# A change to a kernel

A Trainium2 kernel in raw Bass. Each change is traced through the code before it is run; then its result is given, and at the end why.

## The inputs

From the reference program:

~~~python
kernel_name = 'mk_audio_tower_d2_tok_audfeat1024_r4_a8d014'
~~~

The reference program's inputs, by name, type and shape:

~~~text
x: float32 [64, 32, 125]
L0_tok_W: float32 [256, 512]
L0_attn_W_qkv: float32 [256, 4096]
L0_attn_W_out: float32 [2048, 256]
L0_ffn_router_w: float32 [256, 8]
L0_ffn_w1: float32 [8, 256, 704]
L0_ffn_v1: float32 [8, 256, 704]
L0_ffn_w2: float32 [8, 704, 256]
L0_ffn_bias: float32 [256]
L1_attn_w_attn: float32 [256, 768]
L1_attn_b_attn: float32 [768]
L1_attn_la_attn: float32 [256, 16]
L1_attn_lb_attn: float32 [16, 768]
L1_attn_w_proj: float32 [256, 256]
L1_attn_b_proj: float32 [256]
L1_attn_la_proj: float32 [256, 16]
L1_attn_lb_proj: float32 [16, 256]
L1_attn_kv_scale: float32 []
L1_attn_kv_zero_point: float32 []
L1_ffn_W1: float32 [1024, 256]
L1_ffn_b1: float32 [1024]
L1_ffn_W2: float32 [256, 1024]
L1_ffn_b2: float32 [256]
~~~

## The kernel

This version passes the check below. Parts that the changes do not touch are left out, as marked.

~~~python
from contextlib import ExitStack
import concourse.bass as bass
from concourse import mybir
F32 = mybir.dt.float32
BF16 = mybir.dt.bfloat16
I32 = mybir.dt.int32
U32 = mybir.dt.uint32
ALU = mybir.AluOpType
ACT = mybir.ActivationFunctionType
AX = mybir.AxisListType
RMAX = bass.bass_isa.ReduceOp.max
P = 128
B, S, D = 64, 15, 256
T = B * S
NC = 2
TC = T // NC
GRP = 4 * S
NG = T // GRP
GC = NG // NC
GP = 64
NT = T // 120
DK = D // P
KT_TOK = 512 // P
NPAIR = 8
HD0 = 64
NE, F = 8, 704
WE_COLS = DK * 2 * F + 6 * D
W2_AT = DK * 2 * F
EPS = 1e-5
MAGIC = 1.5 * 2.0 ** 23
TOPK = 2
NH1, HD1 = 16, 16
NU = NT // 2
LORA, LORA_SCALE = 16, 2.0
H1 = 1024
HM = H1 // P
NSLOT = (TOPK * T) // P + NE - 1
FH = F // 2
TT = 120
LOGITS_LESS, CHOSEN = 2, 12
def build(nc, a, out, stop=9):
    ctx = ExitStack()
    with ctx:
        def sb(name, shape, dt=F32):
            return ctx.enter_context(nc.sbuf_tensor(name, shape, dt))
        def sem(name):
            return ctx.enter_context(nc.semaphore(name))
        ps = ctx.enter_context(nc.psum_tensor("ps", [P, 8, 512], F32))
        h = sb("h", [P, DK, T])
        hn_flat = sb("hn", [P, DK * NG * GP])
        hn = hn_flat[:, :].rearrange("p (k g t) -> p k g t", k=DK, g=NG)
        hn_dense = hn_flat[:, 0:DK * T].rearrange("p (k t) -> p k t", k=DK)
        ident = sb("ident", [P, P])
        mean_w = sb("mean_w", [P, P])
        eps = sb("eps", [P, 1])
        rstd = sb("rstd", [TT, NC, 4])
        probe = sb("probe", [1, 12])
        experts = sb("experts", [P, NE, WE_COLS])
        arena = sb("arena", [P, 12352])
        def cut(n0, n):
            return arena[:, n0:n0 + n]
        QT_AT, KT_AT, PT_AT, V_AT, OT_AT, S_AT = 0, 1920, 2880, 3840, 5888, 7808
        MASK_AT, WQKV_AT, WOUT_AT = 9856, 10816, 11840
        xp = cut(0, 3840).rearrange("p (c k t) -> p c k t", c=NC, k=KT_TOK)
        w_tok = cut(S_AT, 1024).rearrange("p (k d) -> p k d", k=KT_TOK)
        pe_sb = sb("pe_sb", [P, DK, S])
        ln_xc = cut(V_AT, 1920).rearrange("p (c k t) -> p c k t", c=NC, k=DK)
        ln_sq = cut(V_AT + 1920, 1920).rearrange("p (c k t) -> p c k t", c=NC, k=DK)
        qT = cut(QT_AT, 1920).rearrange("p (g h q) -> p g h q", g=NG, h=2)
        kB = cut(KT_AT, 960).rearrange("p (g r k) -> p g r k", g=GC, r=2)
        pT = cut(PT_AT, 960).rearrange("p (g q) -> p g q", g=GC)
        vB = cut(V_AT, 2048).rearrange("p (g d) -> p g d", g=NG)
        oT = cut(OT_AT, 1920).rearrange("p (h t) -> p h t", h=2)
        sc = cut(S_AT, 2048).rearrange("p (c g r k) -> p c g r k", c=NC, g=GC, r=2)
        mask0 = cut(MASK_AT, 960).rearrange("p (n r k) -> p n r k", n=NPAIR, r=2)
        w_qkv = cut(WQKV_AT, 1024).rearrange("p (k n) -> p k n", k=DK)
        w_out = cut(WOUT_AT, 512).rearrange("p (h n) -> p h n", h=2)
        stat0 = sb("stat0", [P, NC, 3, GC * 2])
        xs = nc.dram_tensor("xs", (NSLOT * P, D), F32, kind="Internal").ap()
        ys = nc.dram_tensor("ys", (NSLOT * P, D), F32, kind="Internal").ap()
        hn_rows = cut(0, 2048).rearrange("p (t d) -> p t d", t=NT)
        x_in_sb = cut(2048, 512).rearrange("p (b d) -> p b d", b=2)
        x_T = cut(2560, 512).rearrange("p (b k s) -> p b k s", b=2, k=DK)
        hid = cut(3072, 2 * F).rearrange("p (b f) -> p b f", b=2)
        hid_T = cut(4480, 1536).rearrange("p (b f s) -> p b f s", b=2, f=6)
        y_sb = cut(6016, 512).rearrange("p (b d) -> p b d", b=2)
        y_got = cut(6528, 4096).rearrange("p (n t d) -> p n t d", n=TOPK, t=NT)
        cmp_a = cut(10624, 512).rearrange("p (t e j) -> p t e j", t=NT, e=NE)
        cmp_b = cut(11136, 512).rearrange("p (t e j) -> p t e j", t=NT, e=NE)
        def small(n0, n, rows=TT):
            return arena[0:rows, 6528 + n0:6528 + n0 + n]
        top = small(0, 8)
        prob = small(8, 64).rearrange("p (t e) -> p t e", t=NT)
        norm = small(72, 16).rearrange("p (n t) -> p n t", n=2)
        rank = small(88, 64).rearrange("p (t e) -> p t e", t=NT)
        chosen = small(152, 72).rearrange("p (t e) -> p t e", e=NE)
        pick = small(224, 128).rearrange("p (n t e) -> p n t e", n=TOPK, t=NT)
        n_tiles = small(352, 8)
        ends_by = small(360, 64).rearrange("p (e j) -> p e j", e=NE)
        ends = small(424, 8)
        begins = small(432, 8)
        slot = small(440, 64).rearrange("p (t e) -> p t e", t=NT)
        picked = small(504, 256).rearrange("p (w n t e) -> p w n t e", w=2, n=TOPK, t=NT)
# ... lines 104 to 111 left out
        before = route_const[:, 0:TT]
# ... lines 113 to 125 left out
        def lay(n0, n):
            return wide[:, n0:n0 + n]
# ... lines 128 to 152 left out
        wtok_in, pe_in, ident_in, mask0_in = sem("wtok_in"), sem("pe_in"), sem("ident_in"), sem("mask0_in")
        wqkv_in, wout_in, expert_in = sem("wqkv_in"), sem("wout_in"), sem("expert_in")
        out_done = sem("out_done")
        ones_set, hn_zeroed, blocks_zeroed = sem("ones_set"), sem("hn_zeroed"), sem("blocks_zeroed")
        keys_zeroed = sem("keys_zeroed")
        tok_done, h_added = sem("tok_done"), sem("h_added")
        ln_mean, ln_xc_set, ln_sq_set = sem("ln_mean"), sem("ln_xc_set"), sem("ln_sq_set")
        ln_var, ln_sd_set, ln_rs_set, hn_set = sem("ln_var"), sem("ln_sd_set"), sem("ln_rs_set"), sem("hn_set")
        ln_spread = sem("ln_spread")
        qk_done, qk_copied, v_done = sem("qk_done"), sem("qk_copied"), sem("v_done")
        v_copied = [sem("v_copied0"), sem("v_copied1")]
        s_done, s_masked, s_max, s_less = sem("s_done"), sem("s_masked"), sem("s_max"), sem("s_less")
        exp_done, sum_done, rec_done, prob_set = sem("exp_done"), sem("sum_done"), sem("rec_done"), sem("prob_set")
        t_done, pt_copied, pv_done, ot_copied = sem("t_done"), sem("pt_copied"), sem("pv_done"), sem("ot_copied")
        wo_done = sem("wo_done")
        xs_zero_set, xs_zeroed, route_in = sem("xs_zero_set"), sem("xs_zeroed"), sem("route_in")
        logits_done, rows_turned, rows_copied = sem("logits_done"), sem("rows_turned"), sem("rows_copied")
        route_step, route_exp, count_done = sem("route_step"), sem("route_exp"), sem("count_done")
        slots_set, gates_set, experts_set, scattered = sem("slots_set"), sem("gates_set"), sem("experts_set"), sem("scattered")
        x_loaded, y_stored = ([sem(f"{name}{b}") for b in range(2)] for name in ("x_loaded", "y_stored"))
        x_turned, x_copied = sem("x_turned"), sem("x_copied")
        up_done, gelu_done, hid_set = sem("up_done"), sem("gelu_done"), sem("hid_set")
        hid_turned, hidT_a, hidT_b = sem("hid_turned"), sem("hidT_a"), sem("hidT_b")
        down_done, y_copied = sem("down_done"), sem("y_copied")
        got = [sem(f"got{t}") for t in range(NT)]
        att1_in, small1_in, bv_in, ffn1_in = sem("att1_in"), sem("small1_in"), sem("bv_in"), sem("ffn1_in")
        lora_done, lora_added, pads_zeroed, lay_zeroed = sem("lora_done"), sem("lora_added"), sem("pads_zeroed"), sem("lay_zeroed")
        late_zeroed = sem("late_zeroed")
        proj1_done, qk1_copied, k1_step, k1_set = (
            sem("proj1_done"), sem("qk1_copied"), sem("k1_step"), sem("k1_set"))
        v1_done, v1_biased, v1_step, v1_copied = sem("v1_done"), sem("v1_biased"), sem("v1_step"), sem("v1_copied")
        inv_set = sem("inv_set")
        s1_done, s1_masked, s1_max, s1_less = sem("s1_done"), sem("s1_masked"), sem("s1_max"), sem("s1_less")
        s1_less_pool = sem("s1_less_pool")
        exp1_done, sum1_done, rec1_done, prob1_set = sem("exp1_done"), sem("sum1_done"), sem("rec1_done"), sem("prob1_set")
        t1_done, pt1_copied, pv1_done, ot1_copied = sem("t1_done"), sem("pt1_copied"), sem("pv1_done"), sem("ot1_copied")
        out1_done, h_att1 = sem("out1_done"), sem("h_att1")
        w_max, w_all, w_step, w_rounded, w_q_set = sem("w_max"), sem("w_all"), sem("w_step"), sem("w_rounded"), sem("w_q_set")
        x_range, x_all, x_step, x_rounded, x_q_set = sem("x_range"), sem("x_all"), sem("x_step"), sem("x_rounded"), sem("x_q_set")
        up1_done, hid1_set = sem("up1_done"), sem("hid1_set")
        hid_range, hid_all, hid_step, hid_rounded, hid_q_set = (
            sem("hid_range"), sem("hid_all"), sem("hid_step"), sem("hid_rounded"), sem("hid_q_set"))
        down1_done, h_biased, final = sem("down1_done"), sem("h_biased"), sem("final")
        y_first, y_mixed, y_turned, h_moe = sem("y_first"), sem("y_mixed"), sem("y_turned"), sem("h_moe")
        def less1(u):
            return (s1_less_pool, u) if u in (1, 2) else (s1_less, 1 if u == 0 else 2)
        def bank(b, n=TC):
            return ps[:, b, 0:n]
        def ln_pe(pe, l, c, wait_h):
            wait_h(pe, c)
            if l == 0 and c == 0:
                pe.wait_ge(ones_set, 3)
            for k in range(DK):
                mm = pe.matmul(bank(4 + c), mean_w[:, :], h[:, k, c * TC:(c + 1) * TC],
                               start=(k == 0), stop=(k == DK - 1))
            mm.then_inc(ln_mean, 1)
        def ln_pe_var(pe, l, c):
            pe.wait_ge(ln_sq_set, 2 * l + c + 1)
            for t in range(4):
                for k in range(DK):
                    mm = pe.matmul(ps[0:TT, 6 + c, t:t + 1], ln_sq[:, c, k, t * TT:(t + 1) * TT], mean_w[:, 0:1],
                                   start=(k == 0), stop=(k == DK - 1))
            mm.then_inc(ln_var, 1)
        def ln_pe_spread(pe, l, c):
            if l == 0 and c == 0:
                pe.wait_ge(ident_in, 16)
            pe.wait_ge(ln_rs_set, 2 * l + c + 1)
            for t in range(4):
                mm = pe.matmul(ps[:, 6 + c, t * TT:(t + 1) * TT], rstd[:, c, t:t + 1].broadcast_to([TT, P]),
                               ident[0:TT, 0:TT], start=True, stop=True)
            mm.then_inc(ln_spread, 1)
        def ln_dve_center(dve, l, c, wait_h):
            wait_h(dve, c)
            dve.wait_ge(ln_mean, 2 * l + c + 1)
            dve.tensor_tensor(ln_xc[:, c, :, :], h[:, :, c * TC:(c + 1) * TC],
                              bank(4 + c).unsqueeze(1).broadcast_to([P, DK, TC]), ALU.subtract).then_inc(ln_xc_set, 1)
        def ln_dve_invert(dve, l, c):
            dve.wait_ge(ln_sd_set, 2 * l + c + 1)
            dve.reciprocal(rstd[:, c, :], rstd[:, c, :]).then_inc(ln_rs_set, 1)
        def ln_dve_scale(dve, l, c):
            dve.wait_ge(ln_spread, 2 * l + c + 1)
            if l == 0 and c == 0:
                dve.wait_ge(hn_zeroed, 1)
            for k in range(DK):
                norm_out = (hn_dense[:, k, c * TC:(c + 1) * TC].rearrange("p (g t) -> p g t", g=GC) if l % 2
                            else hn[:, k, c * GC:(c + 1) * GC, 0:GRP])
                i = dve.tensor_tensor(norm_out,
                                      ln_xc[:, c, k, :].rearrange("p (g t) -> p g t", g=GC),
                                      bank(6 + c).rearrange("p (g t) -> p g t", g=GC), ALU.mult)
            i.then_inc(hn_set, 1)
        def ln_act_square(act, l, c):
            act.wait_ge(ln_xc_set, 2 * l + c + 1)
            act.activation(ln_sq[:, c, :, :], ln_xc[:, c, :, :], ACT.Square).then_inc(ln_sq_set, 1)
        def ln_act_sqrt(act, l, c):
            act.wait_ge(ln_var, 2 * l + c + 1)
            act.activation(rstd[:, c, :], ps[0:TT, 6 + c, 0:4], ACT.Sqrt, bias=eps[0:TT, 0:1]).then_inc(ln_sd_set, 1)
        def added(n, m):
            return DK * NC + DK * n + m + 1
        def h_after_tok(eng, c):
            eng.wait_ge(h_added, DK * (c + 1))
        def h_after_att0(eng, c):
            eng.wait_ge(h_added, added(2 * (NPAIR - 1) + c, DK - 1))
        def h_after_moe(eng, c):
            eng.wait_ge(h_moe, DK * (c + 1))
        def h_after_att1(eng, c):
            eng.wait_ge(h_att1, DK * (c + 1))
        tables = iter(range(12))
        def load_table(act, function):
            n = next(tables)
            act.activation(probe[:, n:n + 1], eps[0:1, :], function)
        block = ctx.enter_context(nc.Block())
        @block.sync
        def _(sp):
            sp.dma_start(w_tok, a["w_tok"]).then_inc(wtok_in, 16)
            for c in range(NC):
                sp.dma_start(xp[:, c, :, :], a["x_patches"][:, c, :, :]).then_inc(x_in[c], 16)
            sp.dma_start(pe_sb[:, :, :], a["pos_enc"]).then_inc(pe_in, 16)
            sp.dma_start(w_qkv, a["w_qkv"][0]).then_inc(wqkv_in, 16)
            sp.dma_start(ident[:, :], a["identity"]).then_inc(ident_in, 16)
            sp.dma_start(mask0[0:120], a["mask0"]).then_inc(mask0_in, 16)
            sp.dma_start(w_out, a["w_out"][0]).then_inc(wout_in, 16)
            sp.dma_start(router[:, :, :], a["router"]).then_inc(route_in, 16)
            sp.dma_start(route_const[:, :], a["route_const"]).then_inc(route_in, 16)
            sp.dma_start(moe_bias[:, :], a["moe_bias"]).then_inc(route_in, 16)
            sp.wait_ge(xs_zero_set, 1)
            sp.dma_start(xs.rearrange("(n p) d -> p n d", p=P),
                         experts[:, NE - 1, 0:D].unsqueeze(1).broadcast_to([P, NSLOT, D])).then_inc(xs_zeroed, 16)
            sp.dma_start(experts[:, 0, :], a["experts"][0]).then_inc(expert_in, 16)
            def next_out_weights(i):
                sp.wait_ge(wo_done, 4 * i)
                sp.dma_start(w_out, a["w_out"][i]).then_inc(wout_in, 16)
            def next_weights(i):
                sp.wait_ge(qk_done, 6 * i)
                sp.dma_start(w_qkv, a["w_qkv"][i]).then_inc(wqkv_in, 16)
            next_weights(1)
            sp.wait_ge(xs_zeroed, 16)
            sp.dma_start(experts[:, 1, :], a["experts"][1]).then_inc(expert_in, 16)
            with sp.Fori(2, NPAIR) as i:
                sp.wait_ge(qk_done, 6 * i)
                sp.dma_start(w_qkv, a["w_qkv"][i]).then_inc(wqkv_in, 16)
                sp.wait_ge(wo_done, 4 * i - 4)
                sp.dma_start(w_out, a["w_out"][i - 1]).then_inc(wout_in, 16)
                sp.dma_start(experts[:, i, :], a["experts"][i]).then_inc(expert_in, 16)
            next_out_weights(NPAIR - 1)
            sp.wait_ge(expert_in, 16 * NE)
            sp.wait_ge(gates_set, 1)
            sp.wait_ge(scattered, 16 * TOPK * NT)
            sp.dma_start(w_att, a["w_att"]).then_inc(att1_in, 16)
            sp.dma_start(cut(0, 512), a["w_proj"]).then_inc(att1_in, 16)
            sp.dma_start(arena[0:LORA, 512:2048], a["lora"]).then_inc(att1_in, 16)
            sp.dma_start(small1, a["small1"]).then_inc(small1_in, 16)
            def load_rows(t, b):
                sp.dma_start(x_in_sb[:, b, :], xs[bass.ts(t, P), :]).then_inc(x_loaded[b], 16)
            def store_rows(t, b):
                sp.wait_ge(y_copied, t + 1)
                sp.dma_start(ys[bass.ts(t, P), :], y_sb[:, b, :]).then_inc(y_stored[b], 16)
            load_rows(0, 0)
            load_rows(1, 1)
            with sp.Fori(1, NSLOT // 2) as u:
                for b in range(2):
                    sp.wait_ge(x_turned, 2 * u + b - 1)
                    load_rows(2 * u + b, b)
                    store_rows(2 * u + b - 2, b)
            store_rows(NSLOT - 2, 0)
            store_rows(NSLOT - 1, 1)
            sp.wait_ge(down_done, NSLOT)
            sp.dma_start(b_v, a["b_v"]).then_inc(bv_in, 16)
            sp.dma_start(w_up, a["w_up"]).then_inc(ffn1_in, 16)
            sp.dma_start(w_down, a["w_down"]).then_inc(ffn1_in, 16)
            for c in range(NC):
                sp.wait_ge(final, c + 1)
                sp.dma_start(out[:, :, c * TC:(c + 1) * TC], out_sb[:, :, c * TC:(c + 1) * TC]).then_inc(out_done, 16)
            sp.wait_ge(out_done, 32)
        @block.tensor
        def _(pe):
            pe.wait_ge(wtok_in, 16)
            for c in range(NC):
                pe.wait_ge(x_in[c], 16)
                for m in range(DK):
                    for k in range(KT_TOK):
                        mm = pe.matmul(bank(2 * c + m), w_tok[:, k, m * P:(m + 1) * P], xp[:, c, k, :],
                                       start=(k == 0), stop=(k == KT_TOK - 1))
                    mm.then_inc(tok_done, 1)
            for c in range(NC):
                ln_pe(pe, 0, c, h_after_tok)
            for c in range(NC):
                ln_pe_var(pe, 0, c)
                ln_pe_spread(pe, 0, c)
            def project_qk(i, c, first, banks):
                if c == 0:
                    pe.wait_ge(wqkv_in, 16 * i + 16)
                for n in range(3):
                    if not (first and c == 0 and n < 2):
                        if c == 0 or n == 2:
                            pe.wait_ge(qk_copied, 6 * i + 3 * c + n - 1)
                        else:
                            pe.wait_ge(v_copied[n], i + 1)
                    col = (n + 2) % 3 * P
                    for k in range(DK):
                        mm = pe.matmul(bank(banks[n]), w_qkv[:, k, col:col + P],
                                       hn[:, k, c * GC:(c + 1) * GC, 0:GRP], start=(k == 0), stop=(k == DK - 1))
                    mm.then_inc(qk_done, 1)
            def scores(i, c, first):
                pe.wait_ge(qk_copied, 6 * i + 3 * c + 3)
                for b in range(2):
                    if not (first and c == 0):
                        pe.wait_ge(s_masked, 4 * i + 2 * c - 1 + b)
                    for g in range(4):
                        mm = pe.matmul(ps[0:2 * GRP, 2 + b, g * 120:(g + 1) * 120],
                                       qT[:, c * GC + 4 * b + g, :, :].rearrange("p h q -> p (h q)"),
                                       kB[:, 4 * b + g, :, :].rearrange("p r k -> p (r k)"), start=True, stop=True)
                    mm.then_inc(s_done, 1)
            def values(i):
                for vb in range(2):
                    pe.wait_ge(qk_copied, 6 * i + 2 + vb)
                    for t in range(4):
                        for k in range(DK):
                            mm = pe.matmul(ps[:, 1 - vb, t * P:(t + 1) * P],
                                           hn[:, k, 8 * vb + 2 * t:8 * vb + 2 * t + 2, :],
                                           w_qkv[:, k, 3 * P:4 * P], start=(k == 0), stop=(k == DK - 1))
                    mm.then_inc(v_done, 1)
            def turn_probs(n, c, first=False):
                pe.wait_ge(prob_set, n + 1)
                for b in range(2):
                    if not first:
                        pe.wait_ge(pt_copied, 2 * n - 1 + b)
                        pe.wait_ge(h_added, added(n - 2, b))
                    for g in range(4):
                        mm = pe.transpose(ps[:, 4 + b, g * 120:(g + 1) * 120],
                                          sc[0:120, c, 4 * b + g, :, :], ident[0:120, 0:120])
                    mm.then_inc(t_done, 1)
            def weigh_values(i, n, c, first=False):
                pe.wait_ge(v_copied[c], i + 1)
                for b in range(2):
                    pe.wait_ge(pt_copied, 2 * n + b + 1)
                    if not first:
                        pe.wait_ge(ot_copied, 2 * n - 1 + b)
                    for g in range(4):
                        mm = pe.matmul(ps[:, 6 + b, g * 120:(g + 1) * 120], vB[:, c * GC + 4 * b + g, :],
                                       pT[:, 4 * b + g, :], start=True, stop=True)
                    mm.then_inc(pv_done, 1)
            def project_out(i, n, c, last=False):
                pe.wait_ge(ot_copied, 2 * n + 2)
                if c == 0:
                    pe.wait_ge(wout_in, 16 * i + 16)
                for m in range(DK):
                    if last:
                        pe.wait_ge(qk_copied, 6 * NPAIR)
                    else:
                        pe.wait_ge(pt_copied, 2 * n + 3 + m)
                    for k in range(2):
                        mm = pe.matmul(bank(m if last else 4 + m), w_out[:, k, m * P:(m + 1) * P],
                                       oT[:, k, c * TC:(c + 1) * TC], start=(k == 0), stop=(k == 1))
                    mm.then_inc(wo_done, 1)
            def pair(i, first=False):
                if first:
                    pe.wait_ge(hn_set, 1)
                project_qk(i, 0, first, [0, 1, 0])
                if not first:
                    turn_probs(2 * i - 1, 1)
                scores(i, 0, first)
                if not first:
                    project_out(i - 1, 2 * i - 2, 0)
                    weigh_values(i - 1, 2 * i - 1, 1)
                else:
                    pe.wait_ge(hn_set, 2)
                values(i)
                project_qk(i, 1, first, [1, 0, 1])
                turn_probs(2 * i, 0, first)
                scores(i, 1, first)
                if not first:
                    project_out(i - 1, 2 * i - 1, 1)
                weigh_values(i, 2 * i, 0, first)
            pair(0, first=True)
            with pe.Fori(1, NPAIR) as i:
                pair(i)
            turn_probs(2 * NPAIR - 1, 1)
            project_out(NPAIR - 1, 2 * NPAIR - 2, 0)
            weigh_values(NPAIR - 1, 2 * NPAIR - 1, 1)
            project_out(NPAIR - 1, 2 * NPAIR - 1, 1, last=True)
            for c in range(NC):
                ln_pe(pe, 1, c, h_after_att0)
            for c in range(NC):
                ln_pe_var(pe, 1, c)
                ln_pe_spread(pe, 1, c)
            pe.wait_ge(route_in, 48)
            for c in range(NC):
                pe.wait_ge(hn_set, 2 + c + 1)
                for t in range(4 * c, 4 * c + 4):
                    for k in range(DK):
                        mm = pe.matmul(ps[0:TT, 4, t * NE:(t + 1) * NE], hn_dense[:, k, t * TT:(t + 1) * TT],
                                       router[:, k, :], start=(k == 0), stop=(k == DK - 1))
                mm.then_inc(logits_done, 1)
            for t in range(NT):
                for k in range(DK):
                    mm = pe.transpose(ps[0:TT, t // 2, (t % 2) * D + k * P:(t % 2) * D + (k + 1) * P],
                                      hn_dense[:, k, t * TT:(t + 1) * TT], ident[:, :])
                if t % 2:
                    mm.then_inc(rows_turned, 1)
            pe.wait_ge(route_step, CHOSEN)
            pos = ps[0:TT, 5, 0:(NT + 1) * NE].rearrange("p (t e) -> p t e", e=NE)
            pe.matmul(pos, ones[:, :], chosen[:, NT, :].unsqueeze(1).broadcast_to([TT, NT + 1, NE]),
                      start=True, stop=False, skip_group_check=True)
            for t in range(NT):
                pe.matmul(pos[:, t + 1:NT + 1, :], ones[:, :],
                          chosen[:, t, :].unsqueeze(1).broadcast_to([TT, NT - t, NE]),
                          start=False, stop=False, skip_group_check=True)
            mm = pe.matmul(pos, before, chosen, start=False, stop=True, skip_group_check=True)
            mm.then_inc(count_done, 1)
            def turn_rows(u, b):
                pe.wait_ge(x_loaded[b], 16 * u + 16)
                for k in range(DK):
                    mm = pe.transpose(ps[:, 7, k * P:(k + 1) * P], x_in_sb[:, b, k * P:(k + 1) * P], ident[:, :])
                mm.then_inc(x_turned, 1)
            def up(t, b, e, banks):
                for j in banks:
                    for k in range(DK):
                        mm = pe.matmul(bank(j, FH), x_T[:, b, k, :],
                                       experts[:, e, k * 2 * F + j * FH:k * 2 * F + (j + 1) * FH],
                                       start=(k == 0), stop=(k == DK - 1))
                    mm.then_inc(up_done, 1)
            def expert_at(t):
                return pe.value_load(expert_of[0:1, bass.ds(t, 1)], min_val=0, max_val=NE - 1)
            def turn_hidden(t, b, first=False):
                pe.wait_ge(hid_set, 2 * t + 2)
                if not first:
                    pe.wait_ge(hidT_a, t)
                    pe.wait_ge(hidT_b, t)
                for f in range(6):
                    n = min(P, F - f * P)
                    mm = pe.transpose(ps[0:n, 4 + f // 4, (f % 4) * P:(f % 4 + 1) * P],
                                      hid[:, b, f * P:f * P + n], ident[:, :])
                    if f in (3, 5):
                        mm.then_inc(hid_turned, 1)
            def down(t, b, first=False):
                e = expert_at(t)
                pe.wait_ge(hidT_a, t + 1)
                pe.wait_ge(hidT_b, t + 1)
                if not first:
                    pe.wait_ge(y_copied, t)
                for f in range(6):
                    n = min(P, F - f * P)
                    mm = pe.matmul(bank(6, D), hid_T[0:n, b, f, :],
                                   experts[0:n, e, W2_AT + f * D:W2_AT + (f + 1) * D], start=(f == 0), stop=(f == 5))
                mm.then_inc(down_done, 1)
            def expert_tile(u, b, at=2):
                t = 2 * u + b
                e = expert_at(t)
                pe.wait_ge(x_copied, t + 1)
                if at > 0:
                    pe.wait_ge(gelu_done, 2 * t)
                up(t, b, e, (0, 1))
                if at > 0:
                    turn_hidden(t - 1, 1 - b, at == 1)
                up(t, b, e, (2, 3))
                if at != 3:
                    turn_rows(u + b, 1 - b)
                if at > 0:
                    down(t - 1, 1 - b, at == 1)
            pe.wait_ge(experts_set, 1)
            turn_rows(0, 0)
            expert_tile(0, 0, at=0)
            expert_tile(0, 1, at=1)
            with pe.Fori(1, NSLOT // 2 - 1) as u:
                expert_tile(u, 0)
                expert_tile(u, 1)
            expert_tile(NSLOT // 2 - 1, 0)
            expert_tile(NSLOT // 2 - 1, 1, at=3)
            turn_hidden(NSLOT - 1, 1)
            down(NSLOT - 1, 1)
            pe.wait_ge(att1_in, 48)
            for k in range(DK):
                for n in range(2):
                    pe.matmul(ps[:, 2 * k + n, 0:384], lora_att_a[:, k * P:(k + 1) * P],
                              lora_att_b[:, n * 384:(n + 1) * 384], start=True, stop=True)
                mm = pe.matmul(bank(4 + k, D), lora_proj_a[:, k * P:(k + 1) * P], lora_proj_b, start=True, stop=True)
            mm.then_inc(lora_done, 1)
            pe.wait_ge(lora_added, 1)
            for t in range(NT):
                pe.wait_ge(y_mixed, t + 1)
                for m in range(DK):
                    mm = pe.transpose(ps[:, 2 * (t // 4) + m, (t % 4) * TT:(t % 4 + 1) * TT],
                                      y_got[0:TT, 0, t, m * P:(m + 1) * P], ident[0:TT, 0:TT])
                mm.then_inc(y_turned, 1)
            for c in range(NC):
                ln_pe(pe, 2, c, h_after_moe)
            for c in range(NC):
                ln_pe_var(pe, 2, c)
                ln_pe_spread(pe, 2, c)
            def project_qk1(c):
                pe.wait_ge(hn_set, 4 + c + 1)
                for n in range(4):
                    if c == 1 and n >= 2:
                        pe.wait_ge(qk1_copied, 4 + n - 1)
                    for k in range(DK):
                        mm = pe.matmul(bank(n if c == 0 else 5 + 2 * (n % 2)), w_att[:, k, n * P:(n + 1) * P],
                                       hn[:, k, c * GC:(c + 1) * GC, 0:GRP], start=(k == 0), stop=(k == DK - 1))
                    mm.then_inc(proj1_done, 1)
            def values1(c):
                pe.wait_ge(hn_set, 4 + c + 1)
                for t in range(4 * c, 4 * c + 4):
                    if c == 1 and t % 2 == 0:
                        pe.wait_ge(v1_biased, t // 2 - 1)
                    for k in range(DK):
                        mm = pe.matmul(ps[:, 4 + 2 * (t // 2 % 2), (t % 2) * D:(t % 2 + 1) * D],
                                       hn[:, k, 2 * t:2 * t + 2, :], w_att[:, k, 2 * D:3 * D],
                                       start=(k == 0), stop=(k == DK - 1))
                    if t % 2:
                        mm.then_inc(v1_done, 1)
            def scores1(u):
                if u == 0:
                    pe.wait_ge(qk1_copied, 4)
                    pe.wait_ge(lay_zeroed, 3)
                pe.wait_ge(k1_set, u // 2 + 1)
                if u > 0:
                    pe.wait_ge(s1_masked, u)
                for n in range(16):
                    al, f, r, half = n // 8, n // 4 % 2, n // 2 % 2, n % 2
                    g = 4 * u + 2 * al + half
                    for j in range(4):
                        at = ((al * 2 + f) * 2 + r) * GRP
                        mm = pe.matmul(ps[64 * half:64 * half + 64, j, at:at + GRP], q1[32 * j:32 * j + 32, f, g, :],
                                       k1[32 * j:32 * j + 32, r, f, g * GRP:(g + 1) * GRP], start=True, stop=True)
                mm.then_inc(s1_done, 1)
            def attend1(u):
                pe.wait_ge(prob1_set, u + 1)
                for n in range(4):
                    if u == 0 and n < 2:
                        pe.wait_ge(v1_biased, 4)
                        pe.wait_ge(qk1_copied, 8)
                    else:
                        pe.wait_ge(pt1_copied, 4 * u + n - 1)
                    for i in range(4):
                        mm = pe.transpose(ps[:, 4 + n % 2, i * P:(i + 1) * P], sc1[u // 2][:, u % 2, i, n, :, :], ident[:, :])
                    mm.then_inc(t1_done, 1)
                pe.wait_ge(v1_copied, min(2, u // 2 + 1))
                pe.wait_ge(pt1_copied, 4 * u + 4)
                if u > 1:
                    pe.wait_ge(ot1_copied, u - 1)
                for f in range(DK):
                    for g in range(4):
                        for j in range(4):
                            mm = pe.matmul(ps[32 * j:32 * j + 32, 6 + u % 2, (4 * f + g) * GRP:(4 * f + g + 1) * GRP],
                                           v1B[:, 4 * u + g, 4 * f + j, :],
                                           pT1[:, u % 2, g // 2, 4 * f + j, (g % 2) * GP:(g % 2) * GP + GRP],
                                           start=True, stop=True)
                mm.then_inc(pv1_done, 1)
            project_qk1(0)
            values1(0)
            project_qk1(1)
            scores1(0)
            values1(1)
            scores1(1)
            scores1(2)
            attend1(0)
            scores1(3)
            for u in range(1, NU):
                attend1(u)
            for c in range(NC):
                pe.wait_ge(ot1_copied, 2 * c + 2)
                if c == 0:
                    pe.wait_ge(s1_masked, NU)
                for m in range(DK):
                    for k in range(DK):
                        mm = pe.matmul(bank(2 * c + m), w_proj[:, k, m * P:(m + 1) * P], oT1[:, k, c * TC:(c + 1) * TC],
                                       start=(k == 0), stop=(k == DK - 1))
                    mm.then_inc(out1_done, 1)
            for c in range(NC):
                ln_pe(pe, 3, c, h_after_att1)
            for c in range(NC):
                ln_pe_var(pe, 3, c)
                ln_pe_spread(pe, 3, c)
            pe.wait_ge(w_q_set, 2)
            for n in range(NC * HM):
                c, m = n // HM, n % HM
                if m == 0:
                    pe.wait_ge(x_q_set, c + 1)
                if n >= 8:
                    pe.wait_ge(hid1_set, n - 7)
                for k in range(DK):
                    mm = pe.matmul(bank(n % 8), w_up_q[:, k, m * P:(m + 1) * P], x_q[:, k, c * TC:(c + 1) * TC],
                                   start=(k == 0), stop=(k == DK - 1))
                mm.then_inc(up1_done, 1)
            pe.wait_ge(hid1_set, HM * NC)
            for k in range(HM):
                pe.wait_ge(hid_q_set, k + 1)
                for c in range(NC):
                    for m in range(DK):
                        mm = pe.matmul(bank(2 * c + m), w_down_q[:, k, m * P:(m + 1) * P],
                                       hid_q[:, k, c * TC:(c + 1) * TC], start=(k == 0), stop=(k == HM - 1))
                        if k == HM - 1:
                            mm.then_inc(down1_done, 1)
        @block.scalar
        def _(act):
            act.wait_ge(ones_set, 3)
            load_table(act, ACT.Sqrt)
            for c in range(NC):
                ln_act_square(act, 0, c)
            for c in range(NC):
                ln_act_sqrt(act, 0, c)
            load_table(act, ACT.Exp)
            def copy_qk(i, c, first, banks):
                for n in range(3):
                    act.wait_ge(qk_done, 6 * i + 3 * c + n + 1)
                    if n == 0:
                        if first and c == 0:
                            act.wait_ge(keys_zeroed, 1)
                        else:
                            act.wait_ge(s_done, 4 * i + 2 * c)
                        for r in range(2):
                            ins = act.activation(kB[HD0 * r:HD0 * (r + 1), :, r, :],
                                                 ps[HD0 * r:HD0 * (r + 1), banks[n], 0:TC]
                                                 .rearrange("p (g k) -> p g k", g=GC), ACT.Copy)
                        ins.then_inc(qk_copied, 1)
                    else:
                        act.activation(qT[:, c * GC:(c + 1) * GC, n - 1, :],
                                       bank(banks[n]).rearrange("p (g q) -> p g q", g=GC), ACT.Copy,
                                       scale=HD0 ** -0.5).then_inc(qk_copied, 1)
            def copy_probs(n, first=False):
                for b in range(2):
                    act.wait_ge(t_done, 2 * n + b + 1)
                    if not first and b == 0:
                        act.wait_ge(pv_done, 2 * n)
                    act.activation(pT[:, 4 * b:4 * b + 4, :], bank(4 + b), ACT.Copy).then_inc(pt_copied, 1)
            def exps(i, c):
                act.wait_ge(s_less, 2 * i + c + 1)
                act.activation(sc[0:120, c, :, :, 0:GRP], sc[0:120, c, :, :, 0:GRP], ACT.Exp).then_inc(exp_done, 1)
            def copy_values(i, first):
                act.wait_ge(v_done, 2 * i + 1)
                if first:
                    act.wait_ge(blocks_zeroed, 1)
                else:
                    act.wait_ge(pv_done, 4 * i - 2)
                for half in range(2):
                    for r in range(2):
# ... lines 688 to 692 left out
            def copy_out(n, c):
                for b in range(2):
                    act.wait_ge(pv_done, 2 * n + b + 1)
                    t0 = c * TC + b * 4 * GRP
                    act.activation(oT[:, :, t0:t0 + 4 * GRP].rearrange("p h (g q) -> p g h q", g=4),
                                   bank(6 + b).rearrange("p (g h q) -> p g h q", g=4, h=2),
                                   ACT.Copy).then_inc(ot_copied, 1)
            def pair(i, first=False):
                copy_qk(i, 0, first, [0, 1, 0])
                if not first:
                    copy_probs(2 * i - 1)
                exps(i, 0)
                if not first:
                    copy_out(2 * i - 1, 1)
                copy_values(i, first)
                copy_qk(i, 1, first, [1, 0, 1])
                copy_probs(2 * i, first)
                exps(i, 1)
                copy_out(2 * i, 0)
            pair(0, first=True)
            with act.Fori(1, NPAIR) as i:
                pair(i)
# ... lines 715 to 728 left out
            def copy_x(t, b):
                act.wait_ge(x_turned, t + 1)
                act.activation(x_T[:, b, :, :], bank(7, D), ACT.Copy).then_inc(x_copied, 1)
            def expert_tile(t, b, at=2):
                for j in range(2):
                    act.wait_ge(up_done, 4 * t + j + 1)
                    act.activation(hid[:, b, j * FH:(j + 1) * FH], bank(j, FH), ACT.Gelu).then_inc(gelu_done, 1)
                if at > 0:
                    copy_hidden(t - 1, 1 - b)
                if at != 3:
                    copy_x(t + 1, 1 - b)
            def copy_hidden(t, b):
                act.wait_ge(hid_turned, 2 * t + 1)
                act.activation(hid_T[:, b, 0:4, :], ps[:, 4, :], ACT.Copy).then_inc(hidT_a, 1)
# ... lines 743 to 756 left out
            def copy_qk1(c):
                for n in range(4):
                    act.wait_ge(proj1_done, 4 * c + n + 1)
                    src = bank(n if c == 0 else 5 + 2 * (n % 2)).rearrange("p (g t) -> p g t", g=GC)
                    if n < 2:
                        act.activation(q1[:, n, c * GC:(c + 1) * GC, 0:GRP], src, ACT.Identity,
                                       bias=b_q[:, n:n + 1], scale=HD1 ** -0.5).then_inc(qk1_copied, 1)
                    else:
                        act.activation(kq[:, c, n - 2, :].rearrange("p (g t) -> p g t", g=GC), src, ACT.Identity,
                                       bias=b_qk[:, n:n + 1]).then_inc(qk1_copied, 1)
            def part_keys1(c):
                act.wait_ge(k1_step, 4 * c + 4)
                for r in range(2):
                    i = act.activation(k1[:, r, :, c * TC:(c + 1) * TC], kq[:, c, :, :], ACT.Copy,
                                       scale=parity[:, r:r + 1])
                i.then_inc(k1_set, 1)
            def copy_values1(c):
                act.wait_ge(v1_step, 4 * c + 4)
                act.wait_ge(lay_zeroed, 3)
                for half in range(2):
                    for r in range(2):
                        i = act.activation(
                            v1B[64 * r:64 * r + 64, GC * c + half:GC * (c + 1):2, :, HD1 * r:HD1 * (r + 1)],
                            v1[64 * half:64 * half + 64, 4 * c:4 * c + 4, :]
                            .rearrange("p t (n r d) -> p t n r d", r=2, d=HD1)[:, :, :, r, :], ACT.Copy)
                i.then_inc(v1_copied, 1)
            def exps1(u):
                act.wait_ge(*less1(u))
                part = sc1_rows[u // 2][:, u % 2, :, 0:GRP]
                act.activation(part, part, ACT.Exp).then_inc(exp1_done, 1)
            def copies1(u):
                for n in range(4):
                    act.wait_ge(t1_done, 4 * u + n + 1)
                    act.activation(pT1[:, u % 2, n // 2, 4 * (n % 2):4 * (n % 2) + 4, :], ps[:, 4 + n % 2, :],
                                   ACT.Copy).then_inc(pt1_copied, 1)
                act.wait_ge(pv1_done, u + 1)
                act.activation(oT1[:, :, u * 4 * GRP:(u + 1) * 4 * GRP], bank(6 + u % 2), ACT.Copy).then_inc(ot1_copied, 1)
# ... lines 794 to 831 left out
        def _(dve):
            dve.memset(mean_w[:, :], 1.0 / D).then_inc(ones_set, 1)
            dve.memset(eps[:, :], EPS).then_inc(ones_set, 1)
            dve.memset(hn[:, :, :, GRP:GP], 0.0).then_inc(hn_zeroed, 1)
# ... lines 836 to 848 left out
            def rows(c):
                return sc[0:120, c, :, :, 0:GRP].rearrange("p g r k -> p (g r) k")
            def stat(c, n):
                return stat0[0:120, c, n, :].unsqueeze(2).broadcast_to([120, 2 * GC, GRP])
# ... lines 853 to 869 left out
            def sums(i, c):
                n = 2 * i + c
                dve.wait_ge(exp_done, n + 1)
                dve.tensor_reduce(stat0[0:120, c, 1, :], rows(c), AX.X, ALU.add).then_inc(sum_done, 1)
                dve.wait_ge(sum_done, n + 1)
                dve.reciprocal(stat0[0:120, c, 2, :], stat0[0:120, c, 1, :]).then_inc(rec_done, 1)
            def copy_values(i, first):
                dve.wait_ge(v_done, 2 * i + 2)
                if first:
                    dve.wait_ge(blocks_zeroed, 1)
                else:
                    dve.wait_ge(pv_done, 4 * i)
                for half in range(2):
                    for r in range(2):
                        ins = dve.tensor_copy(
                            vB[64 * r:64 * r + 64, 8 + half:16:2, 64 * r:64 * r + 64],
                            ps[64 * half:64 * half + 64, 0, 0:512].rearrange("p (t r d) -> p t r d", t=4, r=2)[:, :, r, :])
                ins.then_inc(v_copied[1], 1)
            def add_out(i, c, last=False):
                n = 2 * i + c
                for m in range(DK):
                    dve.wait_ge(wo_done, 2 * n + m + 1)
                    part = h[:, m, c * TC:(c + 1) * TC]
                    dve.tensor_tensor(part, bank(m if last else 4 + m), part, ALU.add).then_inc(h_added, 1)
            def pair(i, first=False):
                mask_and_max(i, 0, first)
                if not first:
                    add_out(i - 1, 0)
                sums(i, 0)
                copy_values(i, first)
                mask_and_max(i, 1, first)
                if not first:
                    add_out(i - 1, 1)
                sums(i, 1)
            pair(0, first=True)
            with dve.Fori(1, NPAIR) as i:
                pair(i)
            add_out(NPAIR - 1, 0)
            add_out(NPAIR - 1, 1, last=True)
            for c in range(NC):
                ln_dve_center(dve, 1, c, h_after_att0)
# ... lines 911 to 914 left out
            def step(ins):
                nonlocal steps
                steps += 1
                ins.then_inc(route_step, 1)
                dve.wait_ge(route_step, steps)
            def over(x, axis, shape):
                return x.unsqueeze(axis).broadcast_to(shape)
# ... lines 922 to 959 left out
            def add_moe(c):
                dve.wait_ge(y_turned, 4 * c + 4)
                for m in range(DK):
                    part = h[:, m, c * TC:(c + 1) * TC]
                    dve.scalar_tensor_tensor(part, bank(2 * c + m), moe_bias[:, m:m + 1], part,
                                             ALU.add, ALU.add).then_inc(h_moe, 1)
            def gate_values(t, b):
                for j in range(2):
                    dve.wait_ge(gelu_done, 2 * t + j + 1)
                    dve.wait_ge(up_done, 4 * t + j + 3)
                    part = hid[:, b, j * FH:(j + 1) * FH]
                    dve.tensor_tensor(part, bank(2 + j, FH), part, ALU.mult).then_inc(hid_set, 1)
            def copy_turned(t, b):
                dve.wait_ge(hid_turned, 2 * t + 2)
                dve.tensor_copy(hid_T[:, b, 4, :], ps[:, 5, 0:P])
                dve.tensor_copy(hid_T[0:F - 5 * P, b, 5, :], ps[0:F - 5 * P, 5, P:2 * P]).then_inc(hidT_b, 1)
            def copy_y(u, b, first=False):
                dve.wait_ge(down_done, 2 * u + b + 1)
                if not first:
                    dve.wait_ge(y_stored[b], 16 * u)
                dve.tensor_copy(y_sb[:, b, :], bank(6, D)).then_inc(y_copied, 1)
            def expert_tile(u, b, first=False):
                copy_turned(2 * u + b - 1, 1 - b)
                gate_values(2 * u + b, b)
                copy_y(u + b - 1, 1 - b, first)
            gate_values(0, 0)
            expert_tile(0, 1, first=True)
            expert_tile(1, 0, first=True)
            expert_tile(1, 1)
            with dve.Fori(2, NSLOT // 2) as u:
# ... lines 990 to 1007 left out
            for w, wide_w in enumerate((w_up, w_down)):
                dve.tensor_reduce(q_stat[:, w:w + 1], wide_w, AX.X, ALU.max, apply_absolute_value=True).then_inc(w_max, 1)
            dve.wait_ge(gates_set, 1)
            for t in range(NT):
# ... lines 1012 to 1034 left out
            def to_levels(x, steps, n):
                for s1, s2, op0, op1 in ((inv_scale, kv_zero, ALU.mult, ALU.add), (0.0, 255.0, ALU.max, ALU.min),
                                         (MAGIC, MAGIC, ALU.add, ALU.subtract),
                                         (kv_zero, kv_scale, ALU.subtract, ALU.mult)):
                    dve.tensor_scalar(x, x, s1, s2, op0, op1).then_inc(steps, 1)
                    n += 1
                    dve.wait_ge(steps, n)
            def bias_values1(c):
                for n in range(2):
                    dve.wait_ge(v1_done, 2 * c + n + 1)
                    dve.tensor_tensor(v1[:, 4 * c + 2 * n:4 * c + 2 * n + 2, :],
                                      ps[:, 4 + 2 * n, :].rearrange("p (t n) -> p t n", t=2),
                                      b_v.unsqueeze(1).broadcast_to([P, 2, D]), ALU.add).then_inc(v1_biased, 1)
            def keys1(c):
                dve.wait_ge(qk1_copied, 4 * c + 4)
                to_levels(kq[:, c, :, :], k1_step, 4 * c)
            def values1(c):
                dve.wait_ge(v1_biased, 2 * c + 2)
                to_levels(v1[:, 4 * c:4 * c + 4, :], v1_step, 4 * c)
            def rows1(u):
                return sc1_rows[u // 2][:, u % 2, :, 0:GRP]
            def stats1(u, n):
                return stat1[:, u, n, :].unsqueeze(2).broadcast_to([P, 2 * NH1, GRP])
# ... lines 1058 to 1074 left out
            def sums1(u):
                dve.wait_ge(exp1_done, u + 1)
                dve.tensor_reduce(stat1[:, u, 1, :], rows1(u), AX.X, ALU.add).then_inc(sum1_done, 1)
                dve.wait_ge(sum1_done, u + 1)
                dve.reciprocal(stat1[:, u, 2, :], stat1[:, u, 1, :]).then_inc(rec1_done, 1)
# ... lines 1080 to 1103 left out
            for c in range(NC):
# ... lines 1105 to 1108 left out
                dve.tensor_reduce(q_stat[:, 12 + c:13 + c], part, AX.XY, ALU.max).then_inc(x_range, 1)
                dve.tensor_reduce(q_stat[:, 14 + c:15 + c], part, AX.XY, ALU.min, negate=True).then_inc(x_range, 1)
            def levels(at, all_reduced, step_sem, n):
                dve.wait_ge(all_reduced, 1)
                def col(i):
                    return q_stat[:, at + i:at + i + 1]
                def then(ins):
                    nonlocal n
                    n += 1
                    ins.then_inc(step_sem, 1)
                    dve.wait_ge(step_sem, n)
# ... lines 1120 to 1139 left out
            for n in range(HM):
# ... lines 1141 to 1143 left out
                dve.tensor_reduce(q_stat[:, 32 + n:33 + n], part, AX.XY, ALU.max)
                i = dve.tensor_reduce(q_stat[:, 40 + n:41 + n], part, AX.XY, ALU.min, negate=True)
            i.then_inc(hid_range, 1)
            dve.wait_ge(hid_range, 1)
# ... lines 1148 to 1178 left out
            def normalise(i, c):
                n = 2 * i + c
                pool.wait_ge(rec_done, n + 1)
                part = sc[0:120, c, :, :, 0:GRP].rearrange("p g r k -> p (g r) k")
                pool.tensor_tensor(part, part, stat0[0:120, c, 2, :].unsqueeze(2).broadcast_to([120, 2 * GC, GRP]),
                                   ALU.mult).then_inc(prob_set, 1)
# ... lines 1185 to 1212 left out
            def normalise1(u):
                pool.wait_ge(rec1_done, u + 1)
                part = sc1_rows[u // 2][:, u % 2, :, 0:GRP]
                pool.tensor_tensor(part, part, stat1[:, u, 2, :].unsqueeze(2).broadcast_to([P, 2 * NH1, GRP]),
                                   ALU.mult).then_inc(prob1_set, 1)
            def subtract_max1(u):
                pool.wait_ge(s1_max, u + 1)
                part = sc1_rows[u // 2][:, u % 2, :, 0:GRP]
                pool.tensor_tensor(part, part, stat1[:, u, 0, :].unsqueeze(2).broadcast_to([P, 2 * NH1, GRP]),
                                   ALU.subtract).then_inc(s1_less_pool, 1)
# ... lines 1223 to 1236 left out
def position_table():
    import numpy as np
    pos = np.arange(S, dtype=np.float32)[:, None]
    div = np.exp(np.arange(0, D, 2, dtype=np.float32) * np.float32(-(np.log(10000.0) / D)))
    pe = np.zeros((S, D), dtype=np.float32)
    pe[:, 0::2] = np.sin(pos * div)
    pe[:, 1::2] = np.cos(pos * div)
    return pe
def layer0_mask():
    import numpy as np
    slopes = (np.float64(2.0) ** (-2.0 ** -2.0)) ** np.arange(1, 33, dtype=np.float32)
    slopes = slopes.astype(np.float32)
    b, t = np.divmod(np.arange(GRP), S)
    seen = (b[:, None] == b[None, :]) & (t[:, None] >= t[None, :])
    rel = (t[None, :] - t[:, None]).astype(np.float32)
    m = np.empty((2, GRP, 16, GRP), np.float32)
    for hq in range(2):
        for kv in range(16):
            m[hq, :, kv, :] = np.where(seen, slopes[2 * kv + hq] * rel, np.float32(-1e30))
    return m.reshape(120, 8, 2, GRP)
def layer1_masks():
    import numpy as np
    b, t = np.divmod(np.arange(GRP), S)
    seen = (b[:, None] == b[None, :]) & (t[:, None] >= t[None, :])
    m = np.zeros((2, GP, GRP), np.float32)
    m[:, 0:GRP, :] = np.where(seen, np.float32(0), np.float32(-1e30))
    odd = (np.arange(P) // HD1) % 2
    return np.concatenate([np.stack([1 - odd, odd], axis=1).astype(np.float32), m.reshape(P, GRP)], axis=1)
def kernel(**inputs):
# ... lines 1266 to 1296 left out
    arrays["route_const"] = np.concatenate([(r120[:, None] < r120[None, :]).astype(np.float32),
                                            np.tile(row, (TT, 1))], axis=1)
# ... lines 1299 to 1314 left out
    for name, x in arrays.items():
        x = np.ascontiguousarray(x)
        sent[name + "_dram"] = x
        aps[name] = nc.dram_tensor(name + "_dram", x.shape, mybir.dt.from_np(x.dtype), kind="ExternalInput").ap()
    out = nc.dram_tensor("out_dram", (P, DK, T), F32, kind="ExternalOutput").ap()
# ... lines 1320 to 1324 left out
~~~

## The check

Each version is built for the chip and then run in the instruction-level simulator with its race detector on. The run must end, and the outputs must be finite and agree with the reference within bounds. A version can fail by a data race, a semaphore race, a deadlock, NaN or inf, wrong values, a read of memory that it has not written, or a refusal by the build. The simulator fills memory that was never written with NaN and refuses most reads of bytes that still belong to an earlier tile.

## Change 1, to the kernel above

~~~diff
--- before.py
+++ after.py
@@ -37,6 +37,7 @@
 NSLOT = (TOPK * T) // P + NE - 1
 FH = F // 2
 TT = 120
+WARM_A, WARM_B = 2, 2
 LOGITS_LESS, CHOSEN = 2, 12
 def build(nc, a, out, stop=9):
     ctx = ExitStack()
@@ -213,6 +214,9 @@
                     mm = pe.matmul(ps[0:TT, 6 + c, t:t + 1], ln_sq[:, c, k, t * TT:(t + 1) * TT], mean_w[:, 0:1],
                                    start=(k == 0), stop=(k == DK - 1))
             mm.then_inc(ln_var, 1)
+        def keep_warm(pe, n):
+            for _ in range(n):
+                pe.matmul(bank(0, P), mean_w[:, :], mean_w[:, :], start=True, stop=True)
         def ln_pe_spread(pe, l, c):
             if l == 0 and c == 0:
                 pe.wait_ge(ident_in, 16)
@@ -335,8 +339,10 @@
                     mm.then_inc(tok_done, 1)
             for c in range(NC):
                 ln_pe(pe, 0, c, h_after_tok)
+            keep_warm(pe, WARM_A)
             for c in range(NC):
                 ln_pe_var(pe, 0, c)
+                keep_warm(pe, WARM_B)
                 ln_pe_spread(pe, 0, c)
             def project_qk(i, c, first, banks):
                 if c == 0:
@@ -432,8 +438,10 @@
             project_out(NPAIR - 1, 2 * NPAIR - 1, 1, last=True)
             for c in range(NC):
                 ln_pe(pe, 1, c, h_after_att0)
+            keep_warm(pe, WARM_A)
             for c in range(NC):
                 ln_pe_var(pe, 1, c)
+                keep_warm(pe, WARM_B)
                 ln_pe_spread(pe, 1, c)
             pe.wait_ge(route_in, 48)
             for c in range(NC):
@@ -536,8 +544,10 @@
                 mm.then_inc(y_turned, 1)
             for c in range(NC):
                 ln_pe(pe, 2, c, h_after_moe)
+            keep_warm(pe, WARM_A)
             for c in range(NC):
                 ln_pe_var(pe, 2, c)
+                keep_warm(pe, WARM_B)
                 ln_pe_spread(pe, 2, c)
             def project_qk1(c):
                 pe.wait_ge(hn_set, 4 + c + 1)
@@ -619,8 +629,10 @@
                     mm.then_inc(out1_done, 1)
             for c in range(NC):
                 ln_pe(pe, 3, c, h_after_att1)
+            keep_warm(pe, WARM_A)
             for c in range(NC):
                 ln_pe_var(pe, 3, c)
+                keep_warm(pe, WARM_B)
                 ln_pe_spread(pe, 3, c)
             pe.wait_ge(w_q_set, 2)
             for n in range(NC * HM):
~~~

### Trace

1. Hunks in order:
 - A module constant `WARM_A, WARM_B = 2, 2`.
 - A helper `keep_warm(pe, n)`: n fp32 matmuls into `bank(0, P)`, which is `ps[:, 0, 0:128]`, with `mean_w` as both operands, `start=True, stop=True`, no wait and no increment.
 - Four call sites, for l = 0, 1, 2, 3: two matmuls after both `ln_pe` calls, then two more per c between `ln_pe_var` and `ln_pe_spread`. Each layer gets 6, in total 24. No semaphore, buffer or existing index changes.

2. Operands and names. `bank` is defined above the helper, with `def bank(b, n=TC)`; `P` is 128. The stationary operand is [128,128], the moving operand [128,128], and the output [128,128] fp32, 512 bytes per partition inside one 2 KiB bank. The Trainium skill page "PSUM — Partial Sum Buffer" allows TensorE to write fp32 to PSUM with at most 512 columns. Both operands are in SBUF from partition 0. Legal.

3. Is `mean_w` written before the first warm matmul? `dve.memset(mean_w[:, :], 1.0 / D).then_inc(ones_set, 1)` writes it. `ln_pe(pe, 0, 0, ...)` executes `pe.wait_ge(ones_set, 3)` before the first `keep_warm`, and already reads `mean_w[:, :]` whole. No printed line writes it again. Values are 1/256, so the products are finite.

4. Layer 0: can bank 0 still hold an unread token result? Token projection writes `bank(2 * c + m)`, so bank 0 holds c=0, m=0. `h_after_tok` for c=1 waits `h_added >= 4`. The lines that do the token additions are left out, but `added(0,0)` = 4+0+0+1 = 5 fixes exactly four increments before attention, one per token bank, and `ln_pe` already consumes `h` on those counts. The warm matmuls come after the value 4. The next owner is `project_qk(0, 0, True, [0, 1, 0])`, n=0, on the same queue, with `start=True`.

5. Does that next owner's reader see the warm result? `copy_qk` waits `qk_done >= 1`, raised by a later PE matmul. The skill's TensorE page says matmuls start and complete in program order, so the warm writes have landed earlier, and the projection overwrites all columns 0:480. This closes the write order as well.

6. Layer 1: bank 0 was last written by `project_out(..., last=True)`, m=0. Its reader is `dve.tensor_tensor(part, bank(m if last else 4 + m), ...)`, incrementing `h_added`. `h_after_att0` for c=1 waits `added(15, 1)` = 4+30+1+1 = 36, the last addition, so both bank 0 and bank 1 are read. Earlier readers: `qk_copied >= 48` was waited in `project_out` last, and `v_copied[1] >= 8` in `weigh_values(7, 15, 1)`. The next writer is the row transpose with t=0, `ps[0:TT, 0, ...]`, later in PE order; its reader waits for `rows_turned`. The region 0:128 is rewritten by t=0, k=0 on rows 0:120, and columns up to 512 follow with t=1. A transpose output does not add to the warm values in any case.

7. Layer 2: the y transposes write `ps[:, 2 * (t // 4) + m, ...]`; bank 0 holds c=0, m=0. `add_moe(0)` reads `bank(0)` and raises `h_moe`. `h_after_moe` for c=1 waits 4, so all four banks are read. Is the warm call perhaps placed after only c=0? No: it follows the whole `for c` loop. The next owner is `project_qk1(0)`, n=0, `start=(k == 0)`, in order.

8. Layer 3: `out1` writes `bank(2 * c + m)`, preceded by `s1_masked >= NU`, which frees the scores in bank 0. The readers that raise `h_att1` are partly left out; the count waited by `h_after_att1` for c=1 is 4 = DK*NC, one per output bank. The next owner is up projection n=0, `bank(0)`, first k with `start=True`.

9. Collisions and groups. During each norm phase DVE reads banks 4+c and 6+c, ACT reads `ps[0:TT, 6 + c, 0:4]`; none is bank 0. Could `first_mm` in a warm matmul wipe an open group? It clears bits of bank 0 only, and the `ln_pe`, variance and spread groups sit in banks 4 to 7, each closed before the call. The routing group in bank 5 opens later.

10. Semaphores and progress. `ln_mean`, `ln_var` and `ln_spread` increments stay attached to the same `mm`; the helper does not rebind `mm` and adds no wait. In `ln_pe_var` the increment precedes the warm call, so ACT's square root proceeds and `ln_rs_set` is still reached. No cycle arises.

11. Weighing. No fault was found. The riskiest access is the layer 3 write of bank 0 over the attention output, closed by `eng.wait_ge(h_att1, DK * (c + 1))` at c=1. The forecast is that the version passes.

Verdict before the run: it passes the check (chance of passing: 96 in 100).

### Result

The version passed the check.

## Why change 1 passed

A near version failed with a data race:

~~~text
RaceCondition: Single-core race (core 0)
WRITE(h) without proper synchronization with prior op READ(h) which is PE instruction #1832, but this WRITE is only synchronized with PE instructions through #1828.
Prior Instruction I-2134 :  PE Matmult out=[dt.float32@ps_set:[[4096, 128], [1, 240]]] in=[dt.float32@h_set:[[1920, 128], [1, 240]], dt.float32@mean_w_set:[[128, 128], [1, 128]]] start_tensor_calc=True stop_tensor_calc=True tile_size=(128, 128) tile_position=(0, 0) 
[cut]
~~~

From that version to this one:

~~~diff
--- before.py
+++ after.py
@@ -217,5 +217,5 @@
         def keep_warm(pe, n):
             for _ in range(n):
-                pe.matmul(bank(0, 240), mean_w[:, :], h[:, 0, 0:240], start=True, stop=True)
+                pe.matmul(bank(0, P), mean_w[:, :], mean_w[:, :], start=True, stop=True)
         def ln_pe_spread(pe, l, c):
             if l == 0 and c == 0:
~~~

Each `keep_warm` matmul carries no wait and no increment, so both its bank and its operands must be safe without one. Bank 0 is safe: every call follows both `ln_pe` calls, whose c=1 wait covers the last addition that reads the bank (`h_added` 4 for l = 0 and 36 for l = 1, `h_moe` 4, `h_att1` 4). The next owner is later in PE order.

The operand is the easier place to break, and `bank(0, P), mean_w[:, :], mean_w[:, :]` keeps it right. The only printed write of `mean_w` is the opening memset, and `ln_pe` waits `ones_set` 3 before the first call. No printed line rewrites it, so the new reads hold up no writer.

The near version read `h[:, 0, 0:240]` instead. Its message names a PE matmult reading `h_set` and `mean_w_set` into 240 columns, PE #1832, while a write of `h` was synchronized only through #1828. The rule, from the message, is that a write must be ordered after another engine's earlier reads of the same bytes.

Printed later writes of `h` in layers 0 and 1 wait on later PE increments (`wo_done`, `y_turned`). The failing write is therefore likely a left-out one after the last norm, perhaps the one behind `h_biased`; the message does not name the writer's line.

On a chip. No chip run of this version is shown, and a pass in the simulator leaves that open.

The trace in hindsight. The forecast was right. Step 3 decided the operand side: `mean_w` is set before the first read and not rewritten in print. Steps 4 to 8 decided bank 0. No step's count is false: 24 matmuls, `added(15, 1)` = 36 and `qk_copied` 48 all recount.

One reason in step 6 is wider than its support: "A transpose output does not add to the warm values in any case". The PSUM page says this of 1- and 2-byte elements; these transposes are fp32. The result settles that the values there came out within bounds in the simulator.

Step 11 ranked the bank 0 write as riskiest, while the near run failed on the operand read. Steps 4 and 8 rested on left-out readers, inferred from the semaphore counts. Step 6 states that the reader of the row transposes waits for `rows_turned`, but that wait is in no printed line either.

To carry over. When filler matmuls without an increment are added, check the output bank's last reader and next owner, and also whether any later write of an operand would have to wait for the new read. Here a constant that is written once before the reads needs no such release.
